# Rehousing the last pieces of the modulation matrix and moving the second gate row to the start of the FFN

A Trainium2 kernel in raw Bass, reviewed for correctness before it was run.

## The reference

~~~python
import numpy as np
import jax
import jax.numpy as jnp
def _softmax(x, axis=-1):
    return jax.nn.softmax(x, axis=axis)
def _gelu(x):
    return jax.nn.gelu(x, approximate=True)
def _silu(x):
    return jax.nn.silu(x)
def _sigmoid(x):
    return jax.nn.sigmoid(x)
def _layernorm(x, axis=-1, eps=1e-05):
    m = jnp.mean(x, axis=axis, keepdims=True)
    v = jnp.var(x, axis=axis, keepdims=True)
    return (x - m) / jnp.sqrt(v + eps)
def _scatter_add(tgt, idx, src, axis=0):
    return tgt.at[idx].add(src)
def _segment_sum(src, seg, n):
    return jax.ops.segment_sum(src, seg, n)
kernel_name = 'mk_adaln_d1_jaxref_r4_dd7f69'
def setup_inputs(seed: int=0):
    np.random.seed(seed)
    _w = jnp.asarray
    def _L0_attn_setup():
        import jax, jax.numpy as jnp
        import numpy as np
        BH = 32
        BW = 32
        key = jax.random.key(seed)
        k1, k2, k3, k4 = jax.random.split(key, 4)
        B, S, K, N = (2, 512, 1024, 1024)
        data = jax.random.normal(k1, (B, S, K), dtype=jnp.float32)
        weight = jax.random.normal(k2, (N, K), dtype=jnp.float32) * 0.02
        bias = jax.random.normal(k3, (N,), dtype=jnp.float32) * 0.02
        Nb, Kb = (N // BH, K // BW)
        block_on = jax.random.uniform(k4, (Nb, Kb)) < 0.3
        mask = jnp.repeat(jnp.repeat(block_on, BH, axis=0), BW, axis=1).astype(jnp.int32)
        return {'data': data, 'mask': mask, 'weight': weight, 'bias': bias}
    _L0_attn_in = _L0_attn_setup()
    def _L0_ffn_setup():
        import jax, jax.numpy as jnp
        import numpy as np
        D_MODEL = 1024
        D_FF = 2752
        def _dequant_matmul(x, w_int, s):
            w = w_int.astype(jnp.float32) * s
            return x @ w.T
        key = jax.random.key(seed)
        ks = jax.random.split(key, 7)
        x = jax.random.normal(ks[0], (4, 512, D_MODEL), dtype=jnp.float32)
        gate_w = jax.random.randint(ks[1], (D_FF, D_MODEL), -128, 128, dtype=jnp.int32)
        up_w = jax.random.randint(ks[2], (D_FF, D_MODEL), -128, 128, dtype=jnp.int32)
        down_w = jax.random.randint(ks[3], (D_MODEL, D_FF), -128, 128, dtype=jnp.int32)
        gate_s = jax.random.uniform(ks[4], (D_FF, 1), dtype=jnp.float32) * 0.01
        up_s = jax.random.uniform(ks[5], (D_FF, 1), dtype=jnp.float32) * 0.01
        down_s = jax.random.uniform(ks[6], (D_MODEL, 1), dtype=jnp.float32) * 0.01
        return {'x': x, 'gate_w': gate_w, 'gate_s': gate_s, 'up_w': up_w, 'up_s': up_s, 'down_w': down_w, 'down_s': down_s}
    _L0_ffn_in = _L0_ffn_setup()
    _L0_c = _w((lambda *s: np.random.randn(*s).astype(np.float32) * 0.05)(1, 1024))
    _L0_wmod = _w((lambda *s: np.random.randn(*s).astype(np.float32) * 0.05)(1024, 6 * 1024) * 1024 ** (-0.5))
    _d = {'L0_attn_data': _L0_attn_in['data'], 'L0_attn_mask': _L0_attn_in['mask'], 'L0_attn_weight': _L0_attn_in['weight'], 'L0_attn_bias': _L0_attn_in['bias'], 'L0_ffn_gate_w': _L0_ffn_in['gate_w'], 'L0_ffn_gate_s': _L0_ffn_in['gate_s'], 'L0_ffn_up_w': _L0_ffn_in['up_w'], 'L0_ffn_up_s': _L0_ffn_in['up_s'], 'L0_ffn_down_w': _L0_ffn_in['down_w'], 'L0_ffn_down_s': _L0_ffn_in['down_s'], 'L0_c': _L0_c, 'L0_wmod': _L0_wmod}
    _x0 = _d['L0_attn_data']
    _d['L0_attn_data'] = jax.random.normal(jax.random.fold_in(jax.random.key(seed), 1), (1, 2048, 1024), dtype=_x0.dtype)
    del _x0
    return _d
def reference(L0_attn_data, L0_attn_mask, L0_attn_weight, L0_attn_bias, L0_ffn_gate_w, L0_ffn_gate_s, L0_ffn_up_w, L0_ffn_up_s, L0_ffn_down_w, L0_ffn_down_s, L0_c, L0_wmod):
    def _L0_attn_ref(data, mask, weight, bias):
        import jax, jax.numpy as jnp
        import numpy as np
        BH = 32
        BW = 32
        N, K = weight.shape
        Nb, Kb = (N // BH, K // BW)
        bm = mask.reshape(Nb, BH, Kb, BW).sum(axis=(1, 3)) > 0
        wb = weight.reshape(Nb, BH, Kb, BW) * bm[:, None, :, None].astype(weight.dtype)
        w = wb.reshape(N, K)
        out = jnp.einsum('bsk,nk->bsn', data, w) + bias
        return out
    def _L0_ffn_ref(x, gate_w, gate_s, up_w, up_s, down_w, down_s):
        import jax, jax.numpy as jnp
        import numpy as np
        D_MODEL = 1024
        D_FF = 2752
        def _dequant_matmul(x, w_int, s):
            w = w_int.astype(jnp.float32) * s
            return x @ w.T
        batch, seq_len, hidden = x.shape
        x_flat = x.reshape(-1, hidden).astype(jnp.float32)
        gate = _dequant_matmul(x_flat, gate_w, gate_s)
        up = _dequant_matmul(x_flat, up_w, up_s)
        h = jax.nn.silu(gate) * up
        out = _dequant_matmul(h, down_w, down_s)
        return out.astype(x.dtype).reshape(batch, seq_len, hidden)
    x = L0_attn_data
    mod = (_silu(L0_c) @ L0_wmod).reshape(L0_c.shape[0], 6, 1, -1)
    sa, ca, ga, sb, cb, gb = (mod[:, 0], mod[:, 1], mod[:, 2], mod[:, 3], mod[:, 4], mod[:, 5])
    ga = (2 * (ga >= 0) - 1) * jnp.maximum(jnp.abs(ga), 0.25)
    gb = (2 * (gb >= 0) - 1) * jnp.maximum(jnp.abs(gb), 0.25)
    h = _layernorm(x, axis=-1) * (1 + ca) + sa
    x = x + ga * _L0_attn_ref(h, L0_attn_mask, L0_attn_weight, L0_attn_bias)
    h = _layernorm(x, axis=-1) * (1 + cb) + sb
    x = x + gb * _L0_ffn_ref(h, L0_ffn_gate_w, L0_ffn_gate_s, L0_ffn_up_w, L0_ffn_up_s, L0_ffn_down_w, L0_ffn_down_s)
    return x
_drawn_inputs = setup_inputs
def setup_inputs(seed=0):
    import zlib
    import numpy as np
    out = dict(_drawn_inputs(seed))
    spreads = {}
    factors = {'L0_attn_bias': 7.937}
    for name, (base, spread) in spreads.items():
        noise = np.random.default_rng([zlib.crc32(name.encode()), seed]).standard_normal(out[name].shape)
        drawn = base * np.exp(spread * noise) if base else spread * noise
        out[name] = jnp.asarray(drawn.astype(out[name].dtype))
    for name, factor in factors.items():
        out[name] = (out[name] * factor).astype(out[name].dtype)
    return out
~~~

## The kernel before

This version passed the check below.

Parts that the change does not touch are left out, as marked.

~~~python
from contextlib import ExitStack
import concourse.bass as bass
from concourse import mybir
F32 = mybir.dt.float32
F16 = mybir.dt.float16
I32 = mybir.dt.int32
ALU = mybir.AluOpType
ACT = mybir.ActivationFunctionType
AXX = mybir.AxisListType.X
P = 128
EPS = 1e-5
GATE_FLOOR = 0.25
def adaln_kernel(nc, data, mask, weight, bias, gate_w, gate_s, up_w, up_s, down_w, down_s, c_in, wmod, out):
    T, D = data.shape[1], data.shape[2]
    F = gate_w.shape[0]
    Q = 32
    A = P // Q
    KT = D // P
    KA = D // A
    NT = T // P
    H = 512
    FT = F // P
    FL = F - FT * P
    FA = FT * Q
    NF = FT + 1
    assert FL == P // 2 and NF % 2 == 0 and D == 2 * H and KA == KT * Q
    BT = H // P
    NB = T // H
    NQ = 4
    QB = D // Q // NQ
    FC = 3
    CF = FT // FC
    LO = 2048.0
    W_MAX = 128.0
    x_v = data.rearrange("o (n p) d -> (o n) p d", p=P)
    out_v = out.rearrange("o (n p) d -> (o n) p d", p=P)
    x1_d = nc.dram_tensor("x1_scratch", (NT, P, D), F32).ap()
    h_d = nc.dram_tensor("h_scratch", (NT, P, 2 * D), F16).ap()
# ... lines 39 to 46 left out
    with ExitStack() as ctx:
        ctx.enter_context(nc.allow_non_contiguous_dma(reason="the scales of the weights, once, 22 KB"))
        def sem(name):
            return ctx.enter_context(nc.semaphore(name))
        wgu = ctx.enter_context(nc.sbuf_tensor("wgu", [P, FT * 2 * D + D], F16))
        wgu_u = wgu[:, :].rearrange("p (u e) -> p u e", e=D)
        gbs = ctx.enter_context(nc.sbuf_tensor("gbs", [P, D], F32))
        small = ctx.enter_context(nc.sbuf_tensor("small", [P, 208], F32))
        WORK = nc.sbuf_bytes_remaining // 64 * 64
        work = ctx.enter_context(nc.sbuf_tensor("work", [P, WORK // 4], F32))
# ... lines 57 to 74 left out
        NS = 3
        stg = [carve(0, 4 * D, I32) for _ in range(NS)]
        trn = [carve(0, 4 * D, I32) for _ in range(NS)]
        h2 = carve(1, 2 * 2 * H * NF, F16).rearrange("p (s c t) -> p s c t", s=2, c=NF)
        wd = carve(1, 2 * NF * D, F16).rearrange("p (c d) -> p c d", c=NF)
        hT_in = carve(1, 2 * 2 * D * BT, F16).rearrange("p (t e) -> p t e", t=BT)
        hT = hT_in.rearrange("p t (s c k) -> p s c t k", s=2, c=KT)
# ... lines 82 to 85 left out
        DC = A * CF * Q
        dstg = carve(1, 4 * D, I32)
        dtrn = carve(1, 4 * D, I32)
        pre = wgu[:, :].bitcast(F32)
        wst = [pre[:, 2048 * k:2048 * (k + 1)] for k in range(2)]
        mst = [pre[:, 4096 + 2048 * k:4096 + 2048 * (k + 1)].bitcast(I32) for k in range(2)]
        NM = 3
        PIECE = KT * H
        mp = [pre[:, 8192 + PIECE * k:8192 + PIECE * (k + 1)] for k in range(NM)]
        o = 8192 + NM * PIECE
        acc_a = pre[:, o:o + D]
        blk1 = pre[:, o + D:o + D + P]
        o += D + P
        msum = [pre[:, o + QB * KT * q:o + QB * KT * (q + 1)] for q in range(NQ)]
        acc = [acc_a, hf, acc_a, hf, acc_a, gbs[:, :]]
        ds = z1
        sgn = xt[0]
        ident = carve(0, 4 * P)
        used = [0]
        def cols(n):
            used[0] += n
            assert used[0] <= 208
            return small[:, used[0] - n:used[0]]
        cvec = cols(KT)
        csil = cols(KT)
        colm = cols(4 * KT)
        sgs = cols(NF)
        sus = cols(NF)
        mag = cols(NF)
        bnst = [cols(12) for _ in range(2)]
        mv = [cols(2) for _ in range(2)]
# ... lines 117 to 126 left out
        pA = ctx.enter_context(nc.psum_tensor("pA", [P, 4, H], F32))
        pB = ctx.enter_context(nc.psum_tensor("pB", [P, 4, H], F32))
# ... lines 129 to 131 left out
        sump = [bank[:, 0:QB * KT] for bank in (pA[:, 2], pA[:, 3], pA[:, 1], pB[:, 3])]
        rowp = [pB[:, 2:4, :].rearrange("p h n -> p (h n)"),
                pB[:, 0:2, :].rearrange("p h n -> p (h n)")]
        consts_set = sem("consts_set")
        c_loaded = sem("c_loaded")
        silu_c_done = sem("silu_c_done")
        scales_loaded = sem("scales_loaded")
        bias_loaded = sem("bias_loaded")
        ds_loaded = sem("ds_loaded")
        piece_loaded = [sem(f"piece_loaded{k}") for k in range(NM)]
        dve_summed = sem("dve_summed")
        pool_summed = sem("pool_summed")
        piece_scaled = sem("piece_scaled")
        acc_used = sem("acc_used")
        cols2_copied = sem("cols2_copied")
        m_loaded = [sem(f"m_loaded{k}") for k in range(2)]
        w_loaded = [sem(f"w_loaded{k}") for k in range(2)]
        mask_summed = sem("mask_summed")
        mask_total = sem("mask_total")
        mask_bits = sem("mask_bits")
# ... lines 152 to 187 left out
        h2_done = sem("h2_done")
        h2hi_done = sem("h2hi_done")
        down_done = sem("down_done")
        down_read = sem("down_read")
        tmp_ready = sem("tmp_ready")
        scaled = sem("scaled")
        res_ready = sem("res_ready")
        x1_loaded = [sem(f"x1_loaded{k}") for k in range(4)]
        res_stored = [sem(f"res_stored{k}") for k in range(4)]
        PIECE_COUNT = [16 * (m // NM + 1) for m in range(12)]
        DVE_SUMMED = {0: 2, 2: 4, 3: 6, 4: 7, 5: 8, 6: 10, 8: 12, 10: 13}
        POOL_SUMMED = {1: 2, 7: 4, 9: 6, 11: 7}
        UNIT_INC = 16 * A
        ND = FC * (D // P) + 1
        primed = (h2_done, res_ready, dn_turned, dn_cast, down_read)
        PRIMED = 1
        NCONST = 12
        block = ctx.enter_context(nc.Block())
        class Tile:
            def __init__(self, j, o):
                self.j, self.o = j, o
                self.n, self.half, self.par = 2 * j + o, j + o // 2, o % 2
            def __add__(self, d):
                return Tile(self.j, self.o + d)
        LAST = NT - 1
        FIRST_LOOPED, PAIRS = 5, (NT - 8) // 2
        def static(t, lo, hi):
            return not isinstance(t.n, int) or lo <= t.n <= hi
        def each_tile(eng, step, first=0):
            for i in range(first, FIRST_LOOPED):
                step(Tile(0, i))
            with eng.Fori(0, PAIRS) as j:
# ... lines 220 to 230 left out
        NU = 2 * FT + 1
# ... lines 232 to 234 left out
        def mask_quarter(eng, q):
            w = wst[q % 2].rearrange("p (b i) -> p b i", i=Q)
            bits = msum[q].rearrange("p (b o) -> p b o", o=1).to_broadcast([P, QB * KT, Q])
            eng.tensor_tensor(w, w, bits, ALU.mult).then_inc(w_masked[q % 2], 1)
        def halves_of(v, h, src):
# ... lines 240 to 244 left out
        def wait_summed(eng, m):
            if m in DVE_SUMMED:
                eng.wait_ge(dve_summed, DVE_SUMMED[m])
            else:
                eng.wait_ge(pool_summed, POOL_SUMMED[m])
        @block.sync
        def _(sp):
            def load_x(t):
                sp.dma_start(xt[t.par], x_v[t.n]).then_inc(x_loaded[t.par], 16)
            def load_piece(m):
                if m >= NM:
                    wait_summed(sp, m - NM)
                dst = mp[m % NM].rearrange("p (t n) -> p t n", t=KT)
                sp.dma_start(dst, mod_v[:, :, m * H:(m + 1) * H]).then_inc(piece_loaded[m % NM], 16)
            def load_units(t):
                for s, u, c, g in units(t):
                    if static(t, 3, NT):
                        sp.wait_ge(unit_turned, u - NS + 1)
                    dst = stg[s].rearrange("p (b k) -> p b k", b=A)
                    for a in range(A):
                        rows = slice(Q * a, Q * (a + 1))
                        if isinstance(c, int) and c == FT:
                            for gg in range(2):
                                sp.dma_start(dst[rows, 2 * gg:2 * gg + 2], gu_l[gg][a]).then_inc(unit_loaded[s], 16)
                        else:
                            sp.dma_start(dst[rows], gu_v[g][c, a]).then_inc(unit_loaded[s], 16)
            def load_mask(q):
                if q >= 2:
                    sp.wait_ge(mask_summed, q - 1)
                for a in range(A):
                    sp.dma_start(mst[q % 2].rearrange("p (b k) -> p b k", b=QB)[Q * a:Q * (a + 1)], m_v[q, a])\
# ... lines 276 to 283 left out
            sp.dma_start(cvec, c_in.rearrange("o (p t) -> (o p) t", p=P)).then_inc(c_loaded, 16)
            load_x(Tile(0, 0))
            load_piece(0)
            load_piece(1)
            load_x(Tile(0, 1))
            load_piece(2)
            load_piece(3)
            for pair in range(NQ // 2):
                for q in (2 * pair, 2 * pair + 1):
                    load_mask(q)
                for q in (2 * pair, 2 * pair + 1):
                    load_weight(q)
            load_piece(4)
            load_piece(5)
            for i in range(2):
                sp.wait_ge(x_copied, i + 1)
                sp.wait_ge(z_done[0], i + 1)
                load_x(Tile(0, i + 2))
            for m in range(6, 9):
                load_piece(m)
            def step(t):
                if static(t, 1, LAST - 3):
                    sp.wait_ge(z_done[0], t.n + 2)
                    sp.wait_ge(xg_ready, t.n + 2)
                    load_x(t + 3)
                if isinstance(t.n, int) and t.n == 1:
                    load_piece(9)
                if static(t, 1, LAST - 1):
                    load_units(t + 1)
                if isinstance(t.n, int) and t.n == 2:
                    load_piece(10)
                    load_piece(11)
            each_tile(sp, step, 1)
            sp.wait_ge(t_done[0], NT)
            sp.dma_start(ds, down_s.rearrange("n o -> o n").to_broadcast([P, D])).then_inc(ds_loaded, 16)
            def load_h(b):
                sp.dma_start(hT_in, h_blk[b].rearrange("p t e -> p t e")).then_inc(ht_loaded, 16)
            sp.wait_ge(unit_turned, NU)
            sp.wait_ge(xg_ready, NT)
            for k in range(2):
                sp.wait_ge(h_stored[k], 16 * (BT // 2))
            load_h(0)
            sp.wait_ge(unit_cast, NU)
            def load_dn(v, dq, fq):
                sp.wait_ge(dn_turned, v + PRIMED)
                for a in range(A):
                    dst = dstg[Q * a:Q * (a + 1), 0:DC].rearrange("p (b k) -> p b k", b=A)
                    sp.dma_start(dst, dn_v[dq, fq, a]).then_inc(dn_loaded, 16)
            with sp.Fori(0, D // P) as dq:
                for fq in range(FC):
                    load_dn(FC * dq + fq, dq, fq)
            sp.wait_ge(dn_turned, ND - 1 + PRIMED)
            for a in range(A):
                dst = dstg[Q * a:Q * (a + 1), :].rearrange("p (b k) -> p b k", k=Q)
                sp.dma_start(dst, dn_l[a % 2]).then_inc(dn_loaded, 16)
            sp.wait_ge(dn_cast, ND + PRIMED)
            G = 2 * BT
            def load_x1(b, g):
                if not isinstance(b, int) or b or g >= 4:
                    sp.wait_ge(res_stored[g % 4], 32 * b + 16 * (g // 4))
                sp.dma_start(io[g % 4], x1_d[BT * b + g // 2, :, (g % 2) * H:(g % 2 + 1) * H])\
                  .then_inc(x1_loaded[g % 4], 16)
            def store_block(b, last):
# ... lines 347 to 350 left out
                if not last:
                    sp.wait_ge(gu_done, NF * b + NF)
                    for k in range(2):
                        sp.wait_ge(h_stored[k], 16 * NT // 2)
# ... lines 355 to 368 left out
        def _(pool):
# ... lines 370 to 395 left out
                pool.tensor_tensor(rstd[L], ve[L], mhalf, ALU.pow).then_inc(rstd_done[L], 1)
            def add_bias(t):
                pool.wait_ge(x_loaded[t.par], 16 * t.half + 16)
                pool.tensor_tensor(xg[t.par], xt[t.par], gab, ALU.add).then_inc(xg_ready, 1)
            rstd_of(0, 0)
            pool.tensor_copy(xg[0], xt[0]).then_inc(x_copied, 1)
            rstd_of(0, 1)
            pool.tensor_copy(xg[1], xt[1]).then_inc(x_copied, 1)
            def sum_right(v):
                pool.wait_ge(piece_scaled, {0: 1, 3: 2, 4: 3, 5: 4}[v])
                if v in (3, 4):
                    pool.wait_ge(acc_used, v - 1)
                w = mp[(2 * v + 1) % NM].rearrange("p (t n) -> p t n", t=KT)
                n = KT // 2
                while n > 1:
                    link(pool.tensor_tensor(w[:, 0:n], w[:, 0:n], w[:, n:2 * n], ALU.add))
                    n //= 2
                for (dst, a), (_, b) in zip(halves_of(v, 1, w[:, 0]), halves_of(v, 1, w[:, 1])):
                    pool.tensor_tensor(dst, a, b, ALU.add).then_inc(pool_summed, 1)
            sum_right(0)
            for q in range(0, NQ, 2):
                pool.wait_ge(mask_bits, q + 1)
                pool.wait_ge(w_loaded[0], A * 16 * (q // 2 + 1))
# ... lines 419 to 424 left out
            def step(t):
                tile = t.n if isinstance(t.n, int) else None
                if tile == 3:
                    pool.wait_ge(bounds_in, 4)
                    pool.partition_all_reduce(bma, bmx, P, bass.bass_isa.ReduceOp.max).then_inc(bounds_out, 1)
                if static(t, 0, LAST - 2):
                    rstd_of(0, t.n + 2)
                if tile in (1, 2):
                    sum_right(tile + 2)
                if tile == 0:
                    pool.wait_ge(ga_ready, 1)
                    pool.wait_ge(x_copied, 2)
                    for i in range(2):
                        pool.tensor_tensor(xg[i], xg[i], gab, ALU.add).then_inc(xg_ready, 1)
                for r in trailing(t):
                    lo_part(r)
                if tile == 4:
                    sum_right(5)
                if static(t, 0, LAST):
                    rstd_of(1, t.n)
                    pool.wait_ge(x1_ready, t.n + 1)
                if static(t, 0, LAST - 2):
                    add_bias(t + 2)
                if static(t, 0, LAST):
                    pool.dma_start(x1_d[t.n], x1[t.par]).then_inc(x1_stored[t.par], 16)
            each_tile(pool, step)
            lo_part(Tile(0, LAST))
            def finish(q, k, loaded):
                pool.wait_ge(down_read, q + 1 + PRIMED)
# ... lines 454 to 459 left out
                for k in range(4):
                    finish(4 * r + k, k, 16 * r + 16)
        @block.scalar
        def _(act):
            act.wait_ge(consts_set, NCONST)
            act.wait_ge(c_loaded, 16)
            act.activation(csil, cvec, ACT.Silu).then_inc(silu_c_done, 1)
            def scale_right(v):
                m = 2 * v + 1
                act.wait_ge(piece_loaded[m % NM], PIECE_COUNT[m])
                w = mp[m % NM].rearrange("p (t n) -> p t n", t=KT)
                for t in range(KT):
                    last = act.activation(w[:, t], w[:, t], ACT.Copy, scale=csil[:, t:t + 1])
                last.then_inc(piece_scaled, 1)
            act.wait_ge(silu_c_done, 1)
            scale_right(0)
            act.wait_ge(acc_used, 2)
            act.activation(colm[:, 0:KT], colp[:, 0:KT], ACT.Copy).then_inc(cols1_ready, 1)
            act.activation(colm[:, KT:2 * KT], colp[:, KT:2 * KT], ACT.Copy, bias=1.0).then_inc(cols1_ready, 1)
            act.wait_ge(cols1_ready, 2)
            def shift_scale(dst, src, L):
                for c in range(KT):
                    last = act.activation(dst[:, c, :], src[:, c, :], ACT.Identity,
                                          scale=colm[:, (2 * L + 1) * KT + c:(2 * L + 1) * KT + c + 1],
                                          bias=colm[:, 2 * L * KT + c:2 * L * KT + c + 1])
# ... lines 485 to 488 left out
            def turn_out(t):
                act.wait_ge(t_done[0], t.n + 1)
                if static(t, 2, NT):
                    act.wait_ge(attn_done, t.n - 1)
                shift_scale(hT1[t.par], z1T_c, 0).then_inc(hT1_ready, 1)
            turn_out(Tile(0, 0))
            act.dma_start(gab, bias.rearrange("(o n) -> o n", o=1).to_broadcast([P, D])).then_inc(bias_loaded, 16)
            for s_in, s_col, r in ((gate_s, sgs, 0), (up_s, sus, P // 2)):
                for a in range(A):
                    src = s_in[FA * a:FA * (a + 1), :].rearrange("(c i) o -> i (c o)", i=Q)
                    act.dma_start(s_col[Q * a:Q * (a + 1), 0:FT], src).then_inc(scales_loaded, 16)
                act.dma_start(s_col[r:r + FL, FT:NF], s_in[FT * P:F, :]).then_inc(scales_loaded, 16)
            def cast_units(t):
                for s, u, c, g in units(t):
                    act.wait_ge(unit_turned, u + 1)
                    act.activation(wgu_u[:, 2 * c + g, :], trn[s], ACT.Copy).then_inc(unit_cast, 1)
            def second_input(r):
                act.wait_ge(t_done[1], r.n + 1)
                if static(r, 1, NT):
                    act.wait_ge(lo_ready, r.n)
# ... lines 509 to 513 left out
            def step(t):
                tile = t.n if isinstance(t.n, int) else None
                if static(t, 0, LAST - 1):
                    turn_out(t + 1)
                if tile in (1, 2):
                    scale_right(tile + 2)
                if tile == 2:
                    for k in range(2):
                        act.wait_ge(w_turned[k], NQ // 2)
                if tile == 3:
                    act.wait_ge(cols2_ready, 2)
                    second_input(Tile(0, 0))
                elif tile == 4:
                    second_input(Tile(0, 1))
                    cast_units(Tile(0, 3))
                    second_input(Tile(0, 2))
                    scale_right(5)
                    cast_units(t)
                else:
                    cast_units(t)
                    for r in trailing(t):
                        second_input(r)
                if tile == FIRST_LOOPED - 1:
                    wait_summed(act, 10)
                    wait_summed(act, 11)
            each_tile(act, step)
            def tile_out(n, c, k):
                act.wait_ge(gu_done, n + 1)
                act.wait_ge(h2_done, n + PRIMED)
                act.activation(silu, pA[:, 2 * k, :], ACT.Silu, scale=sgs[:, bass.ds(c, 1)]).then_inc(silu_done, 1)
                act.wait_ge(h2_done, n + 1 + PRIMED)
                act.activation(h2[:, 0, c, :], pA[:, 2 * k + 1, :], ACT.Copy, scale=1.0 / LO).then_inc(h2hi_done, 1)
            def last_tile_out(n):
                k, lo_h, up_h = 2 * ((NF - 1) % 2), slice(0, FL), slice(FL, P)
                act.wait_ge(gu_done, n + 1)
                act.wait_ge(h2_done, n + PRIMED)
                act.activation(silu[up_h], pA[lo_h, k, :], ACT.Silu, scale=sgs[lo_h, FT:NF]).then_inc(silu_done, 1)
                act.wait_ge(h2_done, n + 1 + PRIMED)
                act.activation(h2[lo_h, 0, FT, :], pA[up_h, k, :], ACT.Copy, scale=1.0 / LO)
                act.activation(h2[up_h, 0, FT, :], pA[up_h, k, :], ACT.Copy, scale=1.0 / LO).then_inc(h2hi_done, 1)
            def dn_out(v, dq, fq):
                act.wait_ge(dn_turned, v + 1 + PRIMED)
                dst = wd[:, CF * fq:CF * (fq + 1), bass.ds(P * dq, P)]
                act.activation(dst, dtrn[:, 0:DC].rearrange("p (c d) -> p c d", c=CF), ACT.Copy).then_inc(dn_cast, 1)
            def last_dn_out():
                act.wait_ge(dn_turned, ND + PRIMED)
# ... lines 560 to 587 left out
            with act.Fori(1, NB) as b:
                with act.Fori(0, FT // 2) as j:
                    for k in range(2):
                        tile_out(NF * b + 2 * j + k, 2 * j + k, k)
                tile_out(NF * b + FT - 1, FT - 1, 0)
                last_tile_out(NF * b + FT)
                down_out(b)
        @block.tensor
        def _(pe):
            def transpose(L, t):
                z, dst, taken = ((z1, z1T, hT1_ready), (z2, z2T, hf_ready))[L]
                zc = z.rearrange("p (c k) -> p c k", c=KT)
                pe.wait_ge(z_done[L], t.n + 1)
                if static(t, 1, NT):
                    pe.wait_ge(taken, t.n)
                for c in range(KT):
                    last = pe.transpose(dst[:, c // 4, (c % 4) * P:(c % 4 + 1) * P], zc[:, c], ident)
                last.then_inc(t_done[L], 1)
            def attend(t, h):
                if h == 0:
                    pe.wait_ge(hT1_ready, t.n + 1)
                    if static(t, 2, NT):
                        pe.wait_ge(pair_free, t.n - 1)
                for c in range(KT):
                    last = pe.matmul(pA[:, 2 * t.par + h, :], hT1[t.par][:, c, :], wT[:, c, h * H:(h + 1) * H],
                                     start=(c == 0), stop=(c == KT - 1))
                if h == 1:
                    last.then_inc(attn_done, 1)
            def columns(v, dst):
                for h in range(2):
                    wait_summed(pe, 2 * v + h)
                for c in range(KT):
                    last = pe.matmul(dst[:, c:c + 1], acc[v][:, P * c:P * (c + 1)], one, start=True, stop=True)
                last.then_inc(acc_used, 1)
            def gate_row(v, dst):
                for h in range(2):
                    wait_summed(pe, 2 * v + h)
                for h in range(2):
                    last = pe.matmul(dst[:, h * H:(h + 1) * H], two.to_broadcast([P, P]), acc[v][:, h * H:(h + 1) * H],
                                     start=True, stop=True)
                last.then_inc(acc_used, 1)
            def mask_total_of(q):
                pe.wait_ge(mask_summed, q + 1)
                pe.matmul(sump[q], blk1, msum[q], start=True, stop=True).then_inc(mask_total, 1)
            pe.wait_ge(consts_set, NCONST)
            transpose(0, Tile(0, 0))
            columns(0, colp[:, 0:KT])
            mask_total_of(0)
            mask_total_of(1)
            columns(1, colp[:, KT:2 * KT])
            transpose(0, Tile(0, 1))
            for k in range(2):
                pe.wait_ge(w_turned[k], 1)
            attend(Tile(0, 0), 0)
            mask_total_of(2)
            mask_total_of(3)
            attend(Tile(0, 1), 0)
            for k in range(2):
                pe.wait_ge(w_turned[k], 2)
            attend(Tile(0, 0), 1)
            gate_row(2, rowp[0])
            transpose(0, Tile(0, 2))
            attend(Tile(0, 1), 1)
            def step(t):
                tile = t.n if isinstance(t.n, int) else None
                if static(t, 0, LAST):
                    attend(t, 0)
                if static(t, 0, LAST - 1):
                    transpose(0, t + 1)
                if tile == LAST:
                    gate_row(5, rowp[1])
                if tile == 4:
                    transpose(1, Tile(0, 1))
                elif tile != 3:
                    transpose(1, t + (-2))
                if tile == 4:
                    pe.wait_ge(cols2_copied, 1)
                if static(t, 0, LAST):
                    attend(t, 1)
                if tile == 3:
                    pe.wait_ge(pair_free, 3)
                    for v in (3, 4):
                        columns(v, colp2[:, KT * (v - 3):KT * (v - 2)])
                if tile == 4:
                    transpose(1, Tile(0, 2))
            each_tile(pe, step, 2)
            def gate_up(b, n, c, k):
# ... lines 675 to 689 left out
            def down(b, ts, k):
                q = 2 * BT * b + 2 * ts + k
                pe.wait_ge(pair_free, NT + NF * b + FT)
                for c in range(FT):
                    for s in range(2):
                        pe.matmul(pB[:, 2 * k + s, :], h2[:, s, c, bass.ds(P * ts, P)], wd[:, c, k * H:(k + 1) * H],
                                  start=(c == 0), stop=(c == FT - 1 and s == 1))
                pe.wait_ge(pair_free, NT + NF * b + NF)
                pe.matmul(pB[:, 2 * k, :], h2[:, 0, FT, bass.ds(P * ts, P)], wd[:, FT, k * H:(k + 1) * H],
                          start=False, stop=True).then_inc(down_done, 1)
                pe.wait_ge(down_read, q + PRIMED)
            def ffn_block(b, first):
                pe.wait_ge(unit_cast, NU)
                if first:
                    gate_up(b, 0, 0, 0)
                    transpose(1, Tile(0, LAST))
                    gate_up(b, 1, 1, 1)
                with pe.Fori(1 if first else 0, FT // 2) as j:
                    for k in range(2):
                        gate_up(b, NF * b + 2 * j + k, 2 * j + k, k)
                gate_up(b, NF * b + FT - 1, FT - 1, 0)
                last_gate_up(NF * b + FT)
                pe.wait_ge(hf_ready, NT)
                pe.wait_ge(gb_ready, 1)
                pe.wait_ge(dn_cast, ND + PRIMED)
                with pe.Fori(0, BT) as ts:
                    for k in range(2):
# ... lines 717 to 721 left out
        def _(dve):
# ... lines 723 to 733 left out
            def normalise(L, t):
                z, src = ((z1, xt[t.par]), (z2, x1[t.par]))[L]
                dve.wait_ge(rstd_done[L], t.n + 1)
                if static(t, 1, NT):
                    dve.wait_ge(t_done[L], t.n)
                dve.tensor_scalar(z.rearrange("p (c a i) -> p a c i", c=KT, a=A),
                                  src.rearrange("p (a c i) -> p a c i", c=KT, a=A),
                                  mv[L][:, 0:1], rstd[L], ALU.subtract, ALU.mult).then_inc(z_done[L], 1)
            def norm1(t):
                dve.wait_ge(x_loaded[t.par], 16 * t.half + 16)
                stats(0, t.n, xt[t.par])
                normalise(0, t)
            def residual(t):
                dve.wait_ge(attn_done, t.n + 1)
                if static(t, 2, NT):
                    dve.wait_ge(x1_stored[t.par], 16 * t.half)
# ... lines 750 to 756 left out
            def turn_units(t):
                for s, u, c, g in units(t):
                    dve.wait_ge(unit_loaded[s], UNIT_INC * (t.n - 1) if not (isinstance(c, int) and c == FT)
                                else UNIT_INC * (NT - 2) + 2 * UNIT_INC)
                    if static(t, 3, NT):
                        dve.wait_ge(unit_cast, u - NS + 1)
                    dve.transpose(trn[s].rearrange("p (c b i) -> p c b i", c=KT, b=A),
                                  stg[s].rearrange("p (b c i) -> p c b i", b=A, c=KT)).then_inc(unit_turned, 1)
            def clamp_gate(dst, tmp_row, src):
                link(dve.tensor_scalar(tmp_row, src, 0.0, -0.5, ALU.is_ge, ALU.add))
                link(dve.tensor_scalar(dst.bitcast(I32), src.bitcast(I32), 0x7FFFFFFF, None, ALU.bitwise_and))
                link(dve.scalar_tensor_tensor(out=dst, in0=dst, scalar=2 * GATE_FLOOR, in1=tmp_row,
                                              op0=ALU.max, op1=ALU.mult))
            def sum_half(v, h):
                m = 2 * v + h
                dve.wait_ge(piece_loaded[m % NM], PIECE_COUNT[m])
                if v in (2, 3, 4):
                    dve.wait_ge(acc_used, v - 1)
                w = mp[m % NM].rearrange("p (t n) -> p t n", t=KT)
                link(*[dve.tensor_scalar(dst, src, csil[:, 0:1], None, ALU.mult) for dst, src in halves_of(v, h, w[:, 0])])
                for t in range(1, KT):
                    sums = [dve.scalar_tensor_tensor(out=dst, in0=src, scalar=csil[:, t:t + 1], in1=dst,
                                                     op0=ALU.mult, op1=ALU.add) for dst, src in halves_of(v, h, w[:, t])]
                    if t < KT - 1:
                        link(*sums)
                for i in sums:
                    i.then_inc(dve_summed, 1)
            def mask_sums(q):
                dve.wait_ge(m_loaded[q % 2], A * 16 * (q // 2 + 1))
                dve.tensor_reduce(msum[q], mst[q % 2].rearrange("p (b i) -> p b i", i=Q), AXX, ALU.add)\
                   .then_inc(mask_summed, 1)
            dve.wait_ge(consts_set, NCONST)
            norm1(Tile(0, 0))
            dve.wait_ge(silu_c_done, 1)
            sum_half(0, 0)
            norm1(Tile(0, 1))
            for h in range(2):
                sum_half(1, h)
# ... lines 795 to 820 left out
            def scales():
# ... lines 822 to 850 left out
                dve.tensor_scalar(s_b, s_b, s1, None, ALU.mult).then_inc(cols2_ready, 1)
            def gate_b():
                dve.wait_ge(acc_used, 6)
                clamp_gate(gbs[:, :], sgn, rowp[1])
                dve.wait_ge(ds_loaded, 16)
                dve.scalar_tensor_tensor(out=gbs[:, :], in0=gbs[:, :], scalar=sc[:, 9:10], in1=ds,
                                         op0=ALU.mult, op1=ALU.mult).then_inc(gb_ready, 1)
            def step(t):
                tile = t.n if isinstance(t.n, int) else None
                late_units = tile in (2, 3)
                if tile == 3:
                    scales()
                if not late_units:
                    turn_units(t)
                if static(t, 0, LAST - 2):
                    norm1(t + 2)
                if tile == 0:
                    gate_a()
                if tile == 2:
                    sum_half(4, 0)
                if static(t, 1, NT):
                    normalise(1, t + (-1))
                if static(t, 0, LAST):
                    residual(t)
                if late_units:
                    turn_units(t)
                if tile in (1, 3):
                    sum_half({1: 3, 3: 5}[tile], 0)
            each_tile(dve, step)
            gate_b()
            def tile_out(n, c, k):
                dve.wait_ge(silu_done, n + 1)
                up = pA[:, 2 * k + 1, :]
                dve.scalar_tensor_tensor(out=up, in0=up, scalar=sus[:, bass.ds(c, 1)], in1=silu, op0=ALU.mult, op1=ALU.mult)\
                   .then_inc(h2_done, 1)
                dve.wait_ge(h2_done, n + 1 + PRIMED)
                dve.wait_ge(h2hi_done, n + 1)
                dve.scalar_tensor_tensor(out=h2[:, 1, c, :], in0=h2[:, 0, c, :], scalar=-LO, in1=up,
                                         op0=ALU.mult, op1=ALU.add).then_inc(pair_free, 1)
            def last_tile_out(n):
                up_h = slice(FL, P)
                dve.wait_ge(silu_done, n + 1)
                up = pA[up_h, 2 * ((NF - 1) % 2), :]
                dve.scalar_tensor_tensor(out=up, in0=up, scalar=sus[up_h, FT:NF], in1=silu[up_h], op0=ALU.mult,
                                         op1=ALU.mult).then_inc(h2_done, 1)
                dve.wait_ge(h2_done, n + 1 + PRIMED)
# ... lines 897 to 901 left out
                dve.wait_ge(dn_cast, v + PRIMED)
                dve.transpose(dtrn[:, 0:DC].rearrange("p (c b i) -> p c b i", c=CF, b=A),
                              dstg[:, 0:DC].rearrange("p (b c i) -> p c b i", b=A, c=CF)).then_inc(dn_turned, 1)
            def down_out(b):
                with dve.Fori(0, BT) as ts:
                    for k in range(2):
                        dve.wait_ge(tmp_ready, 2 * BT * b + 2 * ts + k + 1)
                        dve.scalar_tensor_tensor(out=tmp, in0=pB[:, 2 * k + 1, :], scalar=1.0 / LO, in1=tmp,
                                                 op0=ALU.mult, op1=ALU.add).then_inc(down_read, 1)
            tile_out(0, 0, 0)
            tile_out(1, 1, 1)
            with dve.Fori(0, D // P) as j:
                for k in range(2):
                    tile_out(2 * j + 2 + k, 2 * j + 2 + k, k)
                for fq in range(FC):
                    turn_dn(FC * j + fq)
            for c in range(2 * (D // P) + 2, FT - 1):
                tile_out(c, c, c % 2)
            tile_out(FT - 1, FT - 1, 0)
            dve.wait_ge(dn_loaded, A * 16 * ND)
            dve.wait_ge(dn_cast, ND - 1 + PRIMED)
# ... lines 923 to 925 left out
            with dve.Fori(1, NB) as b:
                with dve.Fori(0, FT // 2) as j:
                    for k in range(2):
                        tile_out(NF * b + 2 * j + k, 2 * j + k, k)
                tile_out(NF * b + FT - 1, FT - 1, 0)
                last_tile_out(NF * b + FT)
                down_out(b)
_INS = ['L0_attn_data', 'L0_attn_mask', 'L0_attn_weight', 'L0_attn_bias', 'L0_ffn_gate_w', 'L0_ffn_gate_s',
        'L0_ffn_up_w', 'L0_ffn_up_s', 'L0_ffn_down_w', 'L0_ffn_down_s', 'L0_c', 'L0_wmod']
def kernel(**inputs):
# ... lines 936 to 940 left out
    for name in _INS:
        a = np.ascontiguousarray(inputs[name])
        arrays[f"in_{name}"] = a
        args.append(nc.dram_tensor(f"in_{name}", a.shape, mybir.dt.from_np(a.dtype), kind="ExternalInput").ap())
    shape = np.asarray(inputs['L0_attn_data']).shape
    out = nc.dram_tensor("out_0", shape, F32, kind="ExternalOutput").ap()
# ... lines 947 to 950 left out
~~~

## The change

The change takes the work for the second gate row out of the crowded attention tiles. Piece 9 of the modulation matrix gets its own slot where the mask staging was. Pieces 10 and 11 load late into two slots laid over the middle of each half of `h2`, and VectorE sums both around the first two FFN tiles. The gate row and its clamp follow there. The first attention matmul is split around the last mask totals, and one more tile turns its units late, so that the engines wait less on each other.

~~~diff
--- before.py
+++ after.py
@@ -91,16 +91,18 @@
         mst = [pre[:, 4096 + 2048 * k:4096 + 2048 * (k + 1)].bitcast(I32) for k in range(2)]
         NM = 3
         PIECE = KT * H
         mp = [pre[:, 8192 + PIECE * k:8192 + PIECE * (k + 1)] for k in range(NM)]
+        mp.append(pre[:, 8192 - PIECE:8192])
+        mp += [work[:, (NF * s + 4) * H // 2:(NF * s + 4) * H // 2 + PIECE] for s in range(2)]
         o = 8192 + NM * PIECE
         acc_a = pre[:, o:o + D]
         blk1 = pre[:, o + D:o + D + P]
         o += D + P
         msum = [pre[:, o + QB * KT * q:o + QB * KT * (q + 1)] for q in range(NQ)]
         acc = [acc_a, hf, acc_a, hf, acc_a, gbs[:, :]]
         ds = z1
-        sgn = xt[0]
+        sgn = xt[1]
         ident = carve(0, 4 * P)
         used = [0]
         def cols(n):
             used[0] += n
@@ -137,9 +139,9 @@
         silu_c_done = sem("silu_c_done")
         scales_loaded = sem("scales_loaded")
         bias_loaded = sem("bias_loaded")
         ds_loaded = sem("ds_loaded")
-        piece_loaded = [sem(f"piece_loaded{k}") for k in range(NM)]
+        piece_loaded = [sem(f"piece_loaded{k}") for k in range(NM + 3)]
         dve_summed = sem("dve_summed")
         pool_summed = sem("pool_summed")
         piece_scaled = sem("piece_scaled")
         acc_used = sem("acc_used")
@@ -193,11 +195,12 @@
         scaled = sem("scaled")
         res_ready = sem("res_ready")
         x1_loaded = [sem(f"x1_loaded{k}") for k in range(4)]
         res_stored = [sem(f"res_stored{k}") for k in range(4)]
-        PIECE_COUNT = [16 * (m // NM + 1) for m in range(12)]
-        DVE_SUMMED = {0: 2, 2: 4, 3: 6, 4: 7, 5: 8, 6: 10, 8: 12, 10: 13}
-        POOL_SUMMED = {1: 2, 7: 4, 9: 6, 11: 7}
+        SLOT = [0, 1, 2] * 3 + [3, 4, 5]
+        PIECE_COUNT = [16 * (m // NM + 1) for m in range(3 * NM)] + [16] * 3
+        DVE_SUMMED = {0: 2, 2: 4, 3: 6, 4: 7, 5: 8, 6: 10, 8: 12, 10: 13, 11: 14}
+        POOL_SUMMED = {1: 2, 7: 4, 9: 6}
         UNIT_INC = 16 * A
         ND = FC * (D // P) + 1
         primed = (h2_done, res_ready, dn_turned, dn_cast, down_read)
         PRIMED = 1
@@ -251,12 +254,14 @@
         def _(sp):
             def load_x(t):
                 sp.dma_start(xt[t.par], x_v[t.n]).then_inc(x_loaded[t.par], 16)
             def load_piece(m):
-                if m >= NM:
+                if NM <= m < 3 * NM:
                     wait_summed(sp, m - NM)
-                dst = mp[m % NM].rearrange("p (t n) -> p t n", t=KT)
-                sp.dma_start(dst, mod_v[:, :, m * H:(m + 1) * H]).then_inc(piece_loaded[m % NM], 16)
+                elif m == 3 * NM:
+                    sp.wait_ge(mask_summed, NQ)
+                dst = mp[SLOT[m]].rearrange("p (t n) -> p t n", t=KT)
+                sp.dma_start(dst, mod_v[:, :, m * H:(m + 1) * H]).then_inc(piece_loaded[SLOT[m]], 16)
             def load_units(t):
                 for s, u, c, g in units(t):
                     if static(t, 3, NT):
                         sp.wait_ge(unit_turned, u - NS + 1)
@@ -298,32 +303,31 @@
             for i in range(2):
                 sp.wait_ge(x_copied, i + 1)
                 sp.wait_ge(z_done[0], i + 1)
                 load_x(Tile(0, i + 2))
-            for m in range(6, 9):
+            for m in range(6, 10):
                 load_piece(m)
             def step(t):
                 if static(t, 1, LAST - 3):
                     sp.wait_ge(z_done[0], t.n + 2)
                     sp.wait_ge(xg_ready, t.n + 2)
                     load_x(t + 3)
-                if isinstance(t.n, int) and t.n == 1:
-                    load_piece(9)
                 if static(t, 1, LAST - 1):
                     load_units(t + 1)
-                if isinstance(t.n, int) and t.n == 2:
-                    load_piece(10)
-                    load_piece(11)
             each_tile(sp, step, 1)
-            sp.wait_ge(t_done[0], NT)
-            sp.dma_start(ds, down_s.rearrange("n o -> o n").to_broadcast([P, D])).then_inc(ds_loaded, 16)
             def load_h(b):
                 sp.dma_start(hT_in, h_blk[b].rearrange("p t e -> p t e")).then_inc(ht_loaded, 16)
             sp.wait_ge(unit_turned, NU)
             sp.wait_ge(xg_ready, NT)
             for k in range(2):
                 sp.wait_ge(h_stored[k], 16 * (BT // 2))
             load_h(0)
+            sp.wait_ge(attn_done, NT)
+            sp.wait_ge(z_done[0], NT)
+            load_piece(10)
+            load_piece(11)
+            sp.wait_ge(t_done[0], NT)
+            sp.dma_start(ds, down_s.rearrange("n o -> o n").to_broadcast([P, D])).then_inc(ds_loaded, 16)
             sp.wait_ge(unit_cast, NU)
             def load_dn(v, dq, fq):
                 sp.wait_ge(dn_turned, v + PRIMED)
                 for a in range(A):
@@ -401,12 +405,12 @@
             pool.tensor_copy(xg[0], xt[0]).then_inc(x_copied, 1)
             rstd_of(0, 1)
             pool.tensor_copy(xg[1], xt[1]).then_inc(x_copied, 1)
             def sum_right(v):
-                pool.wait_ge(piece_scaled, {0: 1, 3: 2, 4: 3, 5: 4}[v])
+                pool.wait_ge(piece_scaled, {0: 1, 3: 2, 4: 3}[v])
                 if v in (3, 4):
                     pool.wait_ge(acc_used, v - 1)
-                w = mp[(2 * v + 1) % NM].rearrange("p (t n) -> p t n", t=KT)
+                w = mp[SLOT[2 * v + 1]].rearrange("p (t n) -> p t n", t=KT)
                 n = KT // 2
                 while n > 1:
                     link(pool.tensor_tensor(w[:, 0:n], w[:, 0:n], w[:, n:2 * n], ALU.add))
                     n //= 2
@@ -437,10 +441,8 @@
                     for i in range(2):
                         pool.tensor_tensor(xg[i], xg[i], gab, ALU.add).then_inc(xg_ready, 1)
                 for r in trailing(t):
                     lo_part(r)
-                if tile == 4:
-                    sum_right(5)
                 if static(t, 0, LAST):
                     rstd_of(1, t.n)
                     pool.wait_ge(x1_ready, t.n + 1)
                 if static(t, 0, LAST - 2):
@@ -465,10 +467,10 @@
             act.wait_ge(c_loaded, 16)
             act.activation(csil, cvec, ACT.Silu).then_inc(silu_c_done, 1)
             def scale_right(v):
                 m = 2 * v + 1
-                act.wait_ge(piece_loaded[m % NM], PIECE_COUNT[m])
-                w = mp[m % NM].rearrange("p (t n) -> p t n", t=KT)
+                act.wait_ge(piece_loaded[SLOT[m]], PIECE_COUNT[m])
+                w = mp[SLOT[m]].rearrange("p (t n) -> p t n", t=KT)
                 for t in range(KT):
                     last = act.activation(w[:, t], w[:, t], ACT.Copy, scale=csil[:, t:t + 1])
                 last.then_inc(piece_scaled, 1)
             act.wait_ge(silu_c_done, 1)
@@ -526,17 +528,14 @@
                 elif tile == 4:
                     second_input(Tile(0, 1))
                     cast_units(Tile(0, 3))
                     second_input(Tile(0, 2))
-                    scale_right(5)
+                    wait_summed(act, 9)
                     cast_units(t)
                 else:
                     cast_units(t)
                     for r in trailing(t):
                         second_input(r)
-                if tile == FIRST_LOOPED - 1:
-                    wait_summed(act, 10)
-                    wait_summed(act, 11)
             each_tile(act, step)
             def tile_out(n, c, k):
                 act.wait_ge(gu_done, n + 1)
                 act.wait_ge(h2_done, n + PRIMED)
@@ -602,14 +601,14 @@
                     pe.wait_ge(taken, t.n)
                 for c in range(KT):
                     last = pe.transpose(dst[:, c // 4, (c % 4) * P:(c % 4 + 1) * P], zc[:, c], ident)
                 last.then_inc(t_done[L], 1)
-            def attend(t, h):
+            def attend(t, h, ks=range(KT)):
                 if h == 0:
                     pe.wait_ge(hT1_ready, t.n + 1)
                     if static(t, 2, NT):
                         pe.wait_ge(pair_free, t.n - 1)
-                for c in range(KT):
+                for c in ks:
                     last = pe.matmul(pA[:, 2 * t.par + h, :], hT1[t.par][:, c, :], wT[:, c, h * H:(h + 1) * H],
                                      start=(c == 0), stop=(c == KT - 1))
                 if h == 1:
                     last.then_inc(attn_done, 1)
@@ -634,14 +633,15 @@
             columns(0, colp[:, 0:KT])
             mask_total_of(0)
             mask_total_of(1)
             columns(1, colp[:, KT:2 * KT])
-            transpose(0, Tile(0, 1))
             for k in range(2):
                 pe.wait_ge(w_turned[k], 1)
-            attend(Tile(0, 0), 0)
+            attend(Tile(0, 0), 0, range(KT // 2))
             mask_total_of(2)
             mask_total_of(3)
+            attend(Tile(0, 0), 0, range(KT // 2, KT))
+            transpose(0, Tile(0, 1))
             attend(Tile(0, 1), 0)
             for k in range(2):
                 pe.wait_ge(w_turned[k], 2)
             attend(Tile(0, 0), 1)
@@ -653,10 +653,8 @@
                 if static(t, 0, LAST):
                     attend(t, 0)
                 if static(t, 0, LAST - 1):
                     transpose(0, t + 1)
-                if tile == LAST:
-                    gate_row(5, rowp[1])
                 if tile == 4:
                     transpose(1, Tile(0, 1))
                 elif tile != 3:
                     transpose(1, t + (-2))
@@ -703,8 +701,9 @@
                 if first:
                     gate_up(b, 0, 0, 0)
                     transpose(1, Tile(0, LAST))
                     gate_up(b, 1, 1, 1)
+                    gate_row(5, rowp[1])
                 with pe.Fori(1 if first else 0, FT // 2) as j:
                     for k in range(2):
                         gate_up(b, NF * b + 2 * j + k, 2 * j + k, k)
                 gate_up(b, NF * b + FT - 1, FT - 1, 0)
@@ -768,12 +767,12 @@
                 link(dve.scalar_tensor_tensor(out=dst, in0=dst, scalar=2 * GATE_FLOOR, in1=tmp_row,
                                               op0=ALU.max, op1=ALU.mult))
             def sum_half(v, h):
                 m = 2 * v + h
-                dve.wait_ge(piece_loaded[m % NM], PIECE_COUNT[m])
+                dve.wait_ge(piece_loaded[SLOT[m]], PIECE_COUNT[m])
                 if v in (2, 3, 4):
                     dve.wait_ge(acc_used, v - 1)
-                w = mp[m % NM].rearrange("p (t n) -> p t n", t=KT)
+                w = mp[SLOT[m]].rearrange("p (t n) -> p t n", t=KT)
                 link(*[dve.tensor_scalar(dst, src, csil[:, 0:1], None, ALU.mult) for dst, src in halves_of(v, h, w[:, 0])])
                 for t in range(1, KT):
                     sums = [dve.scalar_tensor_tensor(out=dst, in0=src, scalar=csil[:, t:t + 1], in1=dst,
                                                      op0=ALU.mult, op1=ALU.add) for dst, src in halves_of(v, h, w[:, t])]
@@ -856,9 +855,9 @@
                 dve.scalar_tensor_tensor(out=gbs[:, :], in0=gbs[:, :], scalar=sc[:, 9:10], in1=ds,
                                          op0=ALU.mult, op1=ALU.mult).then_inc(gb_ready, 1)
             def step(t):
                 tile = t.n if isinstance(t.n, int) else None
-                late_units = tile in (2, 3)
+                late_units = tile in (2, 3, 4)
                 if tile == 3:
                     scales()
                 if not late_units:
                     turn_units(t)
@@ -873,12 +872,11 @@
                 if static(t, 0, LAST):
                     residual(t)
                 if late_units:
                     turn_units(t)
-                if tile in (1, 3):
-                    sum_half({1: 3, 3: 5}[tile], 0)
+                if tile == 1:
+                    sum_half(3, 0)
             each_tile(dve, step)
-            gate_b()
             def tile_out(n, c, k):
                 dve.wait_ge(silu_done, n + 1)
                 up = pA[:, 2 * k + 1, :]
                 dve.scalar_tensor_tensor(out=up, in0=up, scalar=sus[:, bass.ds(c, 1)], in1=silu, op0=ALU.mult, op1=ALU.mult)\
@@ -907,10 +905,13 @@
                     for k in range(2):
                         dve.wait_ge(tmp_ready, 2 * BT * b + 2 * ts + k + 1)
                         dve.scalar_tensor_tensor(out=tmp, in0=pB[:, 2 * k + 1, :], scalar=1.0 / LO, in1=tmp,
                                                  op0=ALU.mult, op1=ALU.add).then_inc(down_read, 1)
+            sum_half(5, 0)
             tile_out(0, 0, 0)
+            sum_half(5, 1)
             tile_out(1, 1, 1)
+            gate_b()
             with dve.Fori(0, D // P) as j:
                 for k in range(2):
                     tile_out(2 * j + 2 + k, 2 * j + 2 + k, k)
                 for fq in range(FC):
~~~

## The check

The check is the build for the chip, then a run in the instruction-level simulator with its race detector on. The run must end, and the outputs must be finite and agree with the reference within bounds. The ways it can end:

A. it passes
B. a data race: two accesses to the same memory (SBUF, PSUM or DRAM) that nothing orders, a PSUM bank conflict among them
C. a semaphore race: a wait that different increments can meet, or an increment or clear that is not ordered with a wait and can change what the wait sees
D. deadlock or hang: instructions wait on each other for ever, whether the build finds the cycle, the simulator stops, or the run times out
E. NaN or inf turns up in an output or on the way
F. wrong values: finite, but they differ from the reference by more than the check allows
G. a read of memory that was never written or still holds another tile's data, or an access out of bounds
H. the build refuses the kernel: no space, an operand or instruction that the hardware rules do not allow, or a check of the builder such as low-precision accumulation
I. the chip stops the program with an error

## The review, before the run

**Slots laid over `work` (least trusted).** `mp[4]` is f32 columns 1024..5120 and `mp[5]` is 6656..10752. With `h2` the first `carve(1, ...)`, presumably at offset 0, each half is 22*256 = 5632 columns. The slots are then chunks 4..19 of s=0 and s=1.
- **Later writers.** ACT writes `h2[:, 0, 4]` only after the `h2_done` of tile 4, which VectorE raises after both `sum_half(5, ·)`. VectorE's own `h2[:, 1, 4]` is later in its program. Tiles 0 and 1 touch chunks 0 and 1 only.
- **Earlier owners.** Before loading, SP has waited `unit_turned` NU, `xg_ready` NT, `attn_done` NT and `z_done[0]` NT. These free `stg`, `xt`, `gab`, `wT`, `hT1`, and by implication `z1`. They do not free `xg`, `x1`, `z2`, `hf` or `trn`. The first-phase carve is not shown, so this rests on the slots covering only the freed buffers. The chosen waits fit that.
- **`sgn` and `ds`.** `sgn` moves to `xt[1]`. `ds = z1` now loads after the pieces without a wait on their sums, so `z1` must lie outside both slots and outside chunks 0 and 1. The text shown cannot confirm this.

**Slot 3.** `mp[3]` is columns 4096..8192 of `pre`, exactly both `mst` buffers. `sp.wait_ge(mask_summed, NQ)` follows their last reader. Assuming units are cast in column order, three per tile from tile 2, unit 8 (columns 4096..4608) is the first to overwrite it, in tile 4. `wait_summed(act, 9)` stands before that cast and means `pool_summed` 6. Slots 0..2 are overwritten from unit 16 on. ACT's earlier `cols2_ready` wait follows `columns(3)` and `columns(4)`, which waited for pieces 6 to 9.

**Counts.**
- `dve_summed`: 2, 4, 6, 7, 8, 10, 12, then 13 and 14 for pieces 10 and 11. The order of calls agrees.
- Pool: 2, 4, 6. `piece_scaled`: 1, 2, 3 for v = 0, 3, 4, with `scale_right(5)` and `sum_right(5)` both removed.
- `piece_loaded[3..5]` each get one DMA of 16 and a wait of 16. Slots 0..2 keep 16, 32, 48.
- `acc_used` still reaches 6, with `gate_row(5)` as the sixth.

**Deadlock.**
- SP's wait for `attn_done` 16 needs nothing that SP issues later. `load_piece(9)` waits only for mask sums whose loads were issued before it.
- PE runs `gate_up` 0, the transpose, `gate_up` 1, then `gate_row(5)`, which waits for `dve_summed` 14. VectorE reaches 14 after `tile_out(0)`, which needs only `gate_up` 0. `tile_out(1)` needs `gate_up` 1, already issued. `gate_b` then gets `acc_used` 6. There is no cycle.
- Late units in tile 4: `residual(4)` needs `attn_done` 5, which does not depend on units 6..8. ACT casts units 3..5 earlier in its own tile 4. `load_x(7)` precedes `load_units(5)` on SP.
- PE prologue: `transpose(0, Tile(0, 1))` now follows mask totals 2 and 3. In the VectorE code shown, `t_done[0]` 2 is first needed by `norm1` of tile 2, in the loop.

**PSUM.** The split `attend` leaves the group in `pA[:, 0]` open while `sump[2]` (`pA[:, 1]`) and `sump[3]` (`pB[:, 3]`) are written. These are other banks, so by the Trainium skill's PSUM page no `has_written` bit of the open group is cleared. Start is still set only at c=0. `rowp[1]` is `pB[:, 0:2]`. FFN tiles use `pA`, and `down` waits for `gb_ready`, so the later read of the row is safe.

**`gbs`.** Summed by VectorE, read by PE, and clamped after `acc_used` 6. PE's `down` waits for `gb_ready`.

**Numerics.** Piece 11 uses the multiply-add chain already used for piece 10. Nothing is read before it is written.

A 74%, B 12%, C 1%, D 4%, E 1%, F 4%, G 2%, H 1%, I 1%.

Forecast: A.

## The result

The version passed the check.

## Which parts matter

Each of these was run through the same check:

- the change without its part at lines 326 to 470 (from `sp.wait_ge(unit_cast, NU)`) of the kernel before: failed with a data race ("RaceCondition: Single-core race (core 0) / READ(wgu) without proper synchronization with prior op WRITE(wgu) which is Activation instruction #63, but this READ is only synchronized with Activation instructions through #38. / Prior Instruction I-1031 : ACT Activation wait:S[piece_loaded0]>=16 out=[dt.float32@wgu_set+8192:[[22016, 128], [1, 512]]] in=[dt.float32@wgu_set+8192:[[22016, 128], [1, 512]], 0, dt.float32@small_set+8:[[208, 128], [1, 1]], 0] func=ActivationFunctionType.Copy ")

## Why

**Every user of a slot must change with the slot map.** The run with a part left out decides this one. That part is SP's new block before `sp.wait_ge(unit_cast, NU)`, together with the Pool and ACT lines for `sum_right` and `scale_right`.

Without it, `scale_right` goes back to `mp[m % NM]`. For v = 4, m is 9, so ACT takes slot 0, while `load_piece(9)` fills `mp[3]`. The wait becomes `piece_loaded[0]` at `PIECE_COUNT[9]` = 16, which piece 0 met long before.

The message fits: it shows `wait:S[piece_loaded0]>=16`, output at `wgu_set+8192`, where `mp[0]` begins, and scale from `small_set+8`, the first column of `csil`. Counting ACT's operations and DMA starts in the code shown, with no unit casts in tiles 0 and 1, instruction #63 is the first of `scale_right(4)`. #38 is the last of `turn_out(Tile(0, 1))`.

The read is not named. VectorE's `sum_half(3, 0)` fits: it takes piece 6 from slot 0 after `residual` of tile 1, and that is ordered with ACT through `hT1_ready` 2 and `attn_done` 2. In the full version ACT waits on `piece_loaded[3]` and scales `mp[3]`, and Pool sums `mp[SLOT[9]]`.

**Slot 3.** It covers both `mst` buffers, columns 4096 to 8192 of `pre`. `sp.wait_ge(mask_summed, NQ)` stands after VectorE's last read and before the load. Later, `wait_summed(act, 9)` stands before the casts of tile 4's units, the first to reach column 4096 if tiles from 2 on have three units each, in column order.

**Slots 4 and 5.** With `h2` at the start of `work`, they cover chunks 4 to 19 of each half of `h2`. VectorE runs `sum_half(5, 0)`, `tile_out(0, 0, 0)`, `sum_half(5, 1)`, `tile_out(1, 1, 1)`. ACT writes chunk 4 only after `act.wait_ge(h2_done, n + 1 + PRIMED)` with n = 4, an increment VectorE makes after both sums. Tiles 0 to 3 write chunks 0 to 3, outside the slots. ACT writes the first half, whose piece 10 is summed before `tile_out(0, 0, 0)`. Had slot 5 started at chunk 0 of the second half, VectorE's own write of `h2[:, 1, 0]` in `tile_out(0, 0, 0)` would have landed in piece 11 before `sum_half(5, 1)` sums it (not run).

**The gate row.** On PE the order is `gate_up(b, 0, 0, 0)`, `gate_up(b, 1, 1, 1)`, `gate_row(5, rowp[1])`. The row waits for `dve_summed` 14. VectorE reaches 14 after `tile_out(0)`, which needs ACT's silu and so, of PE's FFN matmuls, only `gate_up` 0, already behind PE. With the row before `gate_up` 0, PE would wait for VectorE and VectorE for PE (not run). `gate_b` waits for `acc_used` 6, the row's own increment.

**The split attention.** `start=(c == 0)` still marks one matmul, and the mask totals between the halves go to other banks, `pA[:, 1]` and `pB[:, 3]`. The Trainium skill's page on PSUM confines a start's clearing of written bits to its own bank. A `start` on the first `c` of each range would have lost the first half of the sum (not run).

**Not settled.** The reverted run lacks the loads of pieces 10 and 11 and of `ds`, but stops earlier at the race. It therefore tests neither `sp.wait_ge(attn_done, NT)` nor `sp.wait_ge(z_done[0], NT)`. The pass shows that slots 4 and 5, `ds` and `sgn` met no unordered neighbour in this run; which wait protects which buffer is not shown. Whether the late units of tile 4 or the moved transpose are needed was not run.

## On a chip

The pass covers one simulated run, and no chip run is shown. The skill's PSUM page says that engines meeting in one bank and quadrant raise an error, and that written bits start as the previous kernel left them. In the code shown, each group touched here sets `start` on its first matmul. The race detector, which covers PSUM bank conflicts, reported none in this run.

## The review in hindsight

The forecast of A was right. Among the steps it rested on were the placement of the `h2` slots at chunks 4 to 19 with ACT held off by `h2_done`, and the PE order that issues `gate_up` 0, which `tile_out(0)` needs, before `gate_row(5)` waits.

The count line "`piece_loaded[3..5]` each get one DMA of 16 and a wait of 16." is right, but it takes for granted that every user switched from `m % NM` to `SLOT`; the review does not list the four places (`load_piece`, `sum_right`, `scale_right`, `sum_half`). The run with a part left out failed on a race with the write of `scale_right`, whose count of 16 was met on the wrong semaphore. All four are in the diff and are right.

The review called the slots over `work` least trusted. No run tests them separately, so that ranking is neither confirmed nor refuted.

## What to carry to other kernels

When buffers stop rotating by index modulo and move to a slot table, list every loader, scaler and reader, and check that each takes the buffer, and the load semaphore where it waits on one, from the table. A count that is right for the new slot can already be met on the old slot's semaphore, so the wait passes at once and the engine can write over another piece's data. The run with the old indexing in `scale_right` ended in just such a data race.
